# A change to a kernel

A Trainium2 kernel in raw Bass. Each change is traced through the code before it is run; then its result is given, and at the end why.

## The inputs

From the reference program:

~~~python
kernel_name = 'mk_decoder_preln_d1_seqx_r8_d09ab9'
~~~

The reference program's inputs, by name, type and shape:

~~~text
x: float32 [32, 64, 256]
ctx_512: float32 [32, 64, 64]
L0_attn_ln_q_g: float32 [256]
L0_attn_ln_q_b: float32 [256]
L0_attn_Wq: float32 [256, 256]
L0_attn_bq: float32 [256]
L0_attn_ln_kv_g: float32 [256]
L0_attn_ln_kv_b: float32 [256]
L0_attn_Wkv: float32 [256, 512]
L0_attn_bkv: float32 [512]
L0_attn_ln_h_g: float32 [16]
L0_attn_ln_h_b: float32 [16]
L0_attn_Wo: float32 [256, 256]
L0_attn_bo: float32 [256]
L0_xattn_Wq: float32 [2048, 256]
L0_xattn_w_kc_q: float32 [16, 128, 192]
L0_xattn_w_kc_kv: float32 [16, 128, 64]
L0_xattn_W_qr: float32 [16, 192, 64]
L0_xattn_W_kr: float32 [16, 64, 64]
L0_xattn_Wo: float32 [256, 2048]
L0_ffn_Wr: float32 [256, 8]
L0_ffn_Wg: float32 [8, 256, 256]
L0_ffn_Wu: float32 [8, 256, 256]
L0_ffn_Wd: float32 [8, 256, 256]
~~~

## The kernel

This version passes the check below. Parts that the changes do not touch are left out, as marked.

~~~python
from contextlib import ExitStack
import numpy as np
import concourse.bass as bass
from concourse import mybir
F32 = mybir.dt.float32
F32R = mybir.dt.float32r
I32 = mybir.dt.int32
ALU = mybir.AluOpType
ACT = mybir.ActivationFunctionType
AX = mybir.AxisListType.X
EPS = 1e-5
B, S, D = 32, 64, 256
P = 128
NT = B * S // P
KD = D // P
H, HD = 16, 16
NP = H // 2
VW = 2 * HD + 2
XH, XK, XC, XQ = 16, 128, 64, 192
HQ = XQ // 2
E, F = 8, 256
KF = F // P
def constants():
# ... lines 24 to 46 left out
    sel = np.zeros((P, 4, P))
# ... lines 48 to 53 left out
    c["before"] = np.tile((i[None, :] < i[:, None]).astype(np.float64).reshape(1, -1), (P, 1))
    c["power"] = np.tile(np.array([[-0.5, -0.5, 0.5, 0.5] + [-0.5] * 32]), (P, 1))
    return {k: np.ascontiguousarray(v, dtype=np.float32) for k, v in c.items()}
class Waits:
    def __init__(self, engine):
        self.engine, self.passed = engine, {}
    def wait_ge(self, sem, n):
        if n > self.passed.get(sem.name, 0):
            self.engine.wait_ge(sem, n)
            self.passed[sem.name] = n
class Space:
    def __init__(self, nc, start):
        self.nc, self.at = nc, start
    def __call__(self, name, shape, dt=F32):
        t = self.nc.alloc_sbuf_tensor_at(name, shape, dt, offset=self.at)
        self.at += (4 * int(np.prod(shape[1:])) + 31) // 32 * 32
        assert self.at <= 229300, (name, self.at)
# ... lines 71 to 96 left out
def decoder(nc, a, const_dram, const_at, out):
    with ExitStack() as ctx:
        ctx.enter_context(nc.allow_non_contiguous_dma(reason="small parameter vectors"))
        sem = lambda name: ctx.enter_context(nc.semaphore(name))
        bank = [ctx.enter_context(nc.psum_tensor(f"bank{i}", [P, 512], F32)) for i in range(8)]
        keep = Space(nc, 16512)
        x = keep("x", [P, NT * D])
        cst = keep("cst", [P, const_at["_"]])
        C = lambda name: cst[:, const_at[name][0]:const_at[name][1]]
        sel = keep("sel", [16, 4, P], F32R)
        stat = keep("stat", [P, 4, 6])
        mv = keep("mv", [P, 4, 2])
        rstd = keep("rstd", [P, 4])
        small = keep("small", [P, 4])
        top = keep("top", [P, 4])
# ... lines 112 to 117 stand in the diff
        ihl = keep("ihl", [P, 16], F32R)
        invT = keep("invT", [16, P], F32R)
        ssb = [keep(f"ssb{i}", [P, 512]) for i in range(2)]
        ex = [keep(f"ex{i}", [P, 512]) for i in range(2)]
        xhat = keep("xhat", [P, 4, D])
        xth = keep("xth", [P, KD, 512], F32R)
        xtl = keep("xtl", [P, KD, 512], F32R)
        ident = C("ident")
        s1 = Space(nc, keep.at)
        yr = [Space(nc, s1.at)("yr0", [P, 2, 512])]
        w1 = s1("w1", [P, KD, 3 * D])
        w1h, w1l = s1("w1h", [P, KD, 3 * D], F32R), s1("w1l", [P, KD, 3 * D], F32R)
# ... lines 130 to 147 left out
        kept_at = s1.at
        wo1 = s1("wo1", [P, KD, D])
        borow = s1("borow", [P, D])
        qT = [s1(f"qT{i}", [P, 2, 256]) for i in range(2)]
        kbd = [s1(f"kbd{i}", [P, 2, 4, P]) for i in range(2)]
        vbd = [s1(f"vbd{i}", [P, 4, NP * VW]) for i in range(2)]
# ... lines 154 to 156 left out
        w2 = Space(nc, keep.at)
        wbh = w2("wbh", [P, KD, 2, XH * HQ], F32R)
        wbl = w2("wbl", [P, KD, 2, XH * HQ], F32R)
        assert w2.at <= kept_at
        wqk = w2("wqk", [P, 4, 2, 3, P])
        w2.at = max(w2.at, keep.at + 4 * 4 * E * KD * F)
# ... lines 163 to 180 left out
        rotated_at = a2.at
        m4 = [[a2(f"m{i}_{n}", [P, 512]) for n in range(4)] for i in range(2)]
        rope = [[a2(f"r{i}_{n}", [P, 512]) for n in range(2)] for i in range(6)]
        queries_at = a2.at
        qc = a2("qc", [P, NP, 512])
        rd = [a2(f"rd{i}", [P, 512]) for i in range(2)]
        s3 = Space(nc, keep.at)
        wgh, wgl = s3("wgh", [P, E, KD, F], F32R), s3("wgl", [P, E, KD, F], F32R)
        wuh, wul = s3("wuh", [P, E, KD, F], F32R), s3("wul", [P, E, KD, F], F32R)
        assert s3.at <= w2.at - 4 * NP * D
        s4 = Space(nc, w2.at)
# ... lines 192 to 197 left out
        assert s4.at <= third
# ... lines 199 to 202 left out
        s5 = Space(nc, max(s4.at, rotated_at))
        raw = [s5(f"raw{i}", [P, 3, KD, F]) for i in range(3)]
        assert s5.at <= queries_at
        wdh, wdl = s5("wdh", [P, E, KF, D], F32R), s5("wdl", [P, E, KF, D], F32R)
        d_cst, d_x0, d_x1, d_w1, d_ln = sem("d_cst"), sem("d_x0"), sem("d_x1"), sem("d_w1"), sem("d_ln")
        d_brow, d_hcol, d_wo1, d_stage = sem("d_brow"), sem("d_hcol"), sem("d_wo1"), sem("d_stage")
        d_ctx, d_wr, d_out = sem("d_ctx"), sem("d_wr"), sem("d_out")
        d_raw = [sem(f"d_raw{i}") for i in range(3)]
        s_phase = sem("phase")
        s_sel, s_zero, s_ones = sem("sel_made"), sem("vbd_zero"), sem("vbd_ones")
        s_bwide, s_w1, s_kcol, s_bias, s_crow, s_csplit = (
            sem("bwide_made"), sem("w1_split"), sem("kcol_made"), sem("bias_rows"), sem("crow_made"), sem("crow_split"))
        s_w1h, s_crh = sem("w1_high"), sem("crow_high")
        s_cvps, s_cvT, s_obps, s_borow = sem("value_bias_T"), sem("cvT_made"), sem("out_bias"), sem("borow_made")
        s_stat, s_mv, s_var, s_top, s_rstd, s_xhat = (
            sem("stat"), sem("mv"), sem("var"), sem("top"), sem("rstd"), sem("xhat"))
        s_xhatT, s_xth, s_xtl, s_hrow = sem("xhatT"), sem("xth"), sem("xtl"), sem("hrow")
        s_qk, s_qkb, s_p2, s_p3, s_p01, s_rotg, s_rotv = (
            sem("qk"), sem("qkb"), sem("p2"), sem("p3"), sem("p01"), sem("rot_g"), sem("rot_v"))
# ... lines 222 to 230 stand in the diff
            sem("keysT_ps"), sem("keysT"), sem("fold_ps"), sem("fold_high"), sem("fold_low"), sem("woT_ps"), sem("woT_a"), sem("woT_v"))
        c_wqk0, c_fps, c_fb = sem("wqk_zero"), sem("fold2_ps"), sem("fold2")
        c_kvc, c_kvt, c_kvr, c_kvbd, c_kvTp, c_kvT = (
            sem("kv_c"), sem("kvt"), sem("kvr"), sem("kvbd"), sem("kvbdT_ps"), sem("kvbdT"))
        c_stat, c_mv, c_var, c_rstd, c_xhat, c_xhatT, c_xth, c_xtl = (
            sem("c_stat"), sem("c_mv"), sem("c_var"), sem("c_rstd"), sem("c_xhat"), sem("c_xhatT"), sem("c_xth"), sem("c_xtl"))
        c_proj, c_rm, c_ropeG, c_ropeV, c_lat, c_qb = (
            sem("c_proj"), sem("c_rm"), sem("c_ropeG"), sem("c_ropeV"), sem("c_lat"), sem("c_qb"))
        c_S, c_ssb, c_ssbT, c_maxs, c_mh, c_ml, c_maxTT, c_maxT, c_shift, c_ex = (
            sem("c_S"), sem("c_ssb"), sem("c_ssbT"), sem("c_maxs"), sem("c_mhigh"), sem("c_mlow"), sem("c_maxTT"), sem("c_maxT"),
            sem("c_shift"), sem("c_ex"))
        c_sums, c_inv, c_ih, c_il, c_ctxv, c_invTT, c_invT, c_spread, c_rd, c_cn, c_co, c_xc = (
            sem("c_sums"), sem("c_inv"), sem("c_ihigh"), sem("c_ilow"), sem("c_ctxv"), sem("c_invTT"), sem("c_invT"),
            sem("c_spread"), sem("c_rd"), sem("c_norm"), sem("c_out"), sem("c_x"))
        e_hi, e_we, e_wd, e_wrh, e_wrl = sem("e_whigh"), sem("e_we"), sem("e_wd"), sem("e_wrh"), sem("e_wrl")
        e_log, e_emax, e_elog, e_exp, e_cmpa, e_cmpb, e_rank, e_top2, e_esum, e_ew = (
            sem("e_logits"), sem("e_emax"), sem("e_elog"), sem("e_exp"), sem("e_cmpa"), sem("e_cmpb"), sem("e_rank"),
            sem("e_top2"), sem("e_esum"), sem("e_ew"))
        e_proj, e_silu, e_gu, e_hh, e_hlG, e_hlV, e_down, e_acc = (
            sem("e_proj"), sem("e_silu"), sem("e_gu"), sem("e_hhigh"), sem("e_hlowG"), sem("e_hlowV"), sem("e_down"), sem("e_acc"))
        def mm(e, o, l, r, start, stop):
            return e.matmul(o, l, r, start=start, stop=stop, skip_group_check=True)
        def mm3(e, o, lh, ll, rh, rl, start, stop):
            mm(e, o, lh, rh, start, False)
            mm(e, o, lh, rl, False, False)
            return mm(e, o, ll, rh, False, stop)
        def transposes(e, pairs):
            for o, i in pairs:
                last = e.transpose(o, i, ident)
            return last
        tile = lambda t, n=1: x[:, t * D:(t + n) * D]
        x3 = x[:, :].rearrange("p (t d) -> p t d", d=D)
        half_cols = lambda c: slice(256 * (c % 2), 256 * (c % 2) + 256)
        cols = lambda c, t: slice(256 * (c % 2) + t * P, 256 * (c % 2) + (t + 1) * P)
        wide = lambda v: v[:, :].rearrange("p (h o) -> p h o", o=1).broadcast_to([P, 64, HD])
        qk_pair = qkb[:, :, :].rearrange("p t (h f two) -> p (t h) f two", f=8, two=2)
        qk_even, qk_odd = qk_pair[:, :, :, 0], qk_pair[:, :, :, 1]
        rot_c = C("rotc").rearrange("p (o f) -> p o f", o=1).broadcast_to([P, 64, 8])
        rot_s = C("rots").rearrange("p (o f) -> p o f", o=1).broadcast_to([P, 64, 8])
# ... lines 270 to 276 stand in the diff
        heads = lambda v: v.rearrange("p (n w) -> p n w", w=VW)
        wqk_rows = {(0, 0): [(0, 96)], (1, 0): [(96, 128)], (1, 1): [(0, 64)], (2, 1): [(64, 128)],
                    (2, 2): [(0, 32)], (3, 2): [(32, 64), (64, 128)]}
        ON_V = (1, 4, 7, 10, 11)
        def on_v(n):
            return sum(q <= n for q in ON_V)
        def wait_rope(w, blk, n):
            if n in ON_V:
                w.wait_ge(c_ropeV, 5 * blk + on_v(n))
            else:
                w.wait_ge(c_ropeG, 7 * blk + n + 1 - on_v(n))
        def wait_rope_free(w, blk, n):
            if n >= 0:
                wait_rope(w, blk, n)
            elif blk:
                wait_rope(w, blk - 1, n + 12)
# ... lines 293 to 345 stand in the diff
                    transposes(e, [(bank[0][:, k * 256 + t * P:k * 256 + (t + 1) * P], an[:, t, k * P:(k + 1) * P])
                                   for k in range(KD) for t in range(2)]).then_inc(s_anT, 1)
                elif s == 4:
                    w.wait_ge(s_aT, c + 1)
                    w.wait_ge(d_wo1, 16)
                    w.wait_ge(s_qkb, min(2 * c + 6, 16))
                    w.wait_ge(s_resid, c)
                    if c >= 6:
                        w.wait_ge(s_fold, 6 if c == 6 else 16)
                    for t in range(2):
                        for k in range(KD):
                            last = mm(e, bank[2][:, t * 256:(t + 1) * 256], aT[:, k, t * P:(t + 1) * P], wo1[:, k, :], k == 0, k == KD - 1)
                    last.then_inc(s_po, 1)
            def normed_T(c, s):
                if s == 1:
# ... lines 361 to 363 left out
                    w.wait_ge(s_keys, 2 * c - 2)
                    transposes(e, [(bank[0][:, k * 256 + t * P:k * 256 + (t + 1) * P], xhat[:, t, k * P:(k + 1) * P])
                                   for k in range(KD) for t in range(2)]).then_inc(s_xhatT, 1)
            def project_rotate(c, s):
                if s in (5, 7):
# ... lines 369 to 382 left out
                    mm(e, o[:, :], onesr[0:1, :], crh[0:1, :], False, False)
                    mm(e, o[:, :], onesr[0:1, :], crl[0:1, :], False, True).then_inc(s_qk, 1)
            def head_norm(c, s):
# ... lines 386 to 395 left out
                elif s in (6, 7):
# ... lines 397 to 401 left out
                    else:
                        w.wait_ge(s_keys, 2 * c + 1)
# ... lines 404 to 443 left out
            def outputs_T(g):
# ... lines 445 to 449 left out
                w.wait_ge(s_ex, 32)
# ... lines 451 to 517 left out
            def latents(blk, g, pair):
                n = 8 * blk + 2 * g + pair
                wait_rope(w, blk, 3 * g + pair + 1)
                wait_rope(w, blk, 3 * g + pair)
# ... lines 522 to 536 left out
            def cross_scores(blk, b):
# ... lines 538 to 542 left out
                mm(e, bank[2 + b % 2][:, :], kvbdT[:, b, :], qc[:, :, b * 64:(b + 1) * 64], True, True).then_inc(c_S, 1)
            def scores_T(blk, b):
# ... lines 545 to 547 left out
                transposes(e, [(bank[6][:, q * P:(q + 1) * P], ssb[b % 2][:, q * P:(q + 1) * P]) for q in range(4)]).then_inc(c_ssbT, 1)
# ... lines 549 to 555 left out
            def max_T(blk, b):
# ... lines 557 to 561 left out
                e.transpose(mrow_cross, mhl[:, :].bitcast(F32), ident).then_inc(c_maxTT, 1)
            def shift(blk, b):
# ... lines 564 to 567 left out
            def contexts(blk, b):
# ... lines 569 to 571 left out
                mm(e, bank[b % 2][:, :], kvbd[:, b, :], ex[b % 2][:, :], True, True).then_inc(c_ctxv, 1)
            def spread_a(blk, b):
                i = 8 * blk + b
                w.wait_ge(c_il, i + 1)
                e.transpose(bank[4][0:16, 0:P], ihl[:, :].bitcast(F32), ident).then_inc(c_invTT, 1)
# ... lines 577 to 606 left out
            def norm_T(blk, m):
                k, half = divmod(m, 2)
# ... lines 609 to 613 left out
                transposes(e, [(bank[7][:, 256 + t * P:256 + (t + 1) * P], xhat[:, 2 * half + t, k * P:(k + 1) * P]) for t in range(2)]).then_inc(c_xhatT, 1)
# ... lines 615 to 671 left out
            def down(blk, n):
                i = 8 * blk + n
                p2 = n % 2
# ... lines 675 to 677 left out
                for half in range(2):
                    w.wait_ge(e_acc, 2 * i - 1 + half)
                    for t in range(2):
                        for k in range(KF):
                            at = slice((2 * half + t) * P, (2 * half + t + 1) * P)
# ... lines 683 to 702 left out
        def vector(e):
# ... lines 704 to 733 left out
            def normed_T(c, s):
                if s == 1:
                    at = half_cols(c)
                    w.wait_ge(s_xth, c + 1)
                    w.wait_ge(s_proj, c - 1)
                    e.tensor_tensor(xtl[:, :, at], two_halves(bank[0]), xth[:, :, at].bitcast(F32), ALU.subtract).then_inc(s_xtl, 1)
# ... lines 740 to 742 left out
                    e.tensor_scalar(hrow[c % 2][:, 2:4], rstd[:, 2:4], 4.0, None, ALU.mult).then_inc(s_hrow, 1)
            def project_rotate(c, s):
                if s == 8:
                    w.wait_ge(s_qkb, 2 * c + 2)
                    w.wait_ge(s_rotg, c)
                    e.tensor_tensor(pv[3], qk_odd, rot_c, ALU.mult).then_inc(s_p3, 1)
                    e.tensor_tensor(pv[0], qk_even, rot_c, ALU.mult)
                elif s == 9:
                    e.tensor_tensor(pv[1], qk_odd, rot_s, ALU.mult).then_inc(s_p01, 1)
                    w.wait_ge(s_p01, c + 1)
                    w.wait_ge(s_ynT, 2 * c - 2)
                    e.tensor_tensor(yr_pair[c % 2][:, :, :, 0], pv[0], pv[1], ALU.subtract).then_inc(s_rotv, 1)
            def head_norm(c, s):
                y3 = yr_head[c % 2]
                if s == 0:
                    w.wait_ge(s_rotv, c + 1)
                    w.wait_ge(s_rotg, c + 1)
                    e.tensor_reduce(hsum[:, :], y3, AX, ALU.add).then_inc(s_hsum, 1)
                elif s == 1:
                    w.wait_ge(s_hsum, c + 1)
                    e.scalar_tensor_tensor(y3, wide(hsum), -1.0 / HD, y3, ALU.mult, ALU.add).then_inc(s_cent, 1)
                elif s == 3:
                    w.wait_ge(s_sq, c + 1)
                    e.tensor_reduce(hvar[:, :], sq[:, :, :].rearrange("p t (h d) -> p (t h) d", d=HD), AX, ALU.add).then_inc(s_hss, 1)
                    w.wait_ge(s_hss, c + 1)
                    w.wait_ge(s_hrow, c + 1)
                    for t in range(2):
                        last = e.tensor_scalar(hvar[:, 32 * t:32 * t + 32], hvar[:, 32 * t:32 * t + 32], hrow[c % 2][:, t:t + 1], EPS, ALU.mult, ALU.add)
                    last.then_inc(s_hvar, 1)
                elif s == 4:
                    w.wait_ge(s_hvar, c + 1)
                    e.tensor_scalar(newton[:, :].bitcast(I32), hvar[:, :].bitcast(I32), 1, None, ALU.logical_shift_right).then_inc(s_newt, 1)
                    e.tensor_scalar(half_v[:, :], hvar[:, :], -0.5, None, ALU.mult)
                    w.wait_ge(s_newt, 11 * c + 1)
                    e.tensor_scalar(hstd[:, :].bitcast(I32), newton[:, :].bitcast(I32), -1.0, float(0x5f3759df), ALU.mult, ALU.add).then_inc(s_newt, 1)
                if s in (4, 5):
                    for n in (0, 1) if s == 4 else (2,):
                        w.wait_ge(s_newt, 11 * c + 2 + 3 * n)
                        e.tensor_tensor(newton[:, :], hstd[:, :], hstd[:, :], ALU.mult).then_inc(s_newt, 1)
                        w.wait_ge(s_newt, 11 * c + 3 + 3 * n)
                        e.tensor_tensor(newton[:, :], newton[:, :], half_v[:, :], ALU.mult).then_inc(s_newt, 1)
                        w.wait_ge(s_newt, 11 * c + 4 + 3 * n)
                        e.scalar_tensor_tensor(hstd[:, :], newton[:, :], 1.5, hstd[:, :], ALU.add, ALU.mult).then_inc(s_newt, 1)
                if s == 5:
                    w.wait_ge(s_newt, 11 * c + 11)
                    for t in range(2):
                        last = e.tensor_scalar(hstd[:, 32 * t:32 * t + 32], hstd[:, 32 * t:32 * t + 32], hrow[c % 2][:, 2 + t:3 + t], None, ALU.mult)
                    last.then_inc(s_yn2, 1)
# ... lines 791 to 809 stand in the diff
                        o4 = heads(bank[6 + t][:, 0:NP * VW])
                        w.wait_ge(s_av, 4 * c + 4)
                        e.reciprocal(rden[:, t, :].rearrange("p (n w) -> p n w", w=2), o4[:, :, 2 * HD:VW]).then_inc(s_rden, 1)
                        w.wait_ge(s_rden, 2 * c + t + 1)
                        w.wait_ge(s_anT, c)
                        last = e.tensor_tensor(
                            an[:, t, :].rearrange("p (n h d) -> p n h d", n=NP, h=2), o4[:, :, 0:2 * HD].rearrange("p n (h d) -> p n h d", h=2),
                            rden[:, t, :].rearrange("p (n h o) -> p n h o", n=NP, o=1).broadcast_to([P, NP, 2, HD]), ALU.mult)
                    last.then_inc(s_an, 1)
                elif s == 5:
                    w.wait_ge(s_po, c + 1)
                    w.wait_ge(s_xb, c + 1)
                    e.tensor_tensor(tile(2 * c, 2), bank[2][:, :], tile(2 * c, 2), ALU.add).then_inc(s_resid, 1)
            def weights():
                w.wait_ge(d_cst, 16)
                w.wait_ge(d_ln, 64)
                for n in range(2):
                    for k in range(KD):
                        last = e.tensor_scalar(bwide[:, n, k, :], C("ones"), lncol[:, 2 * n + 1, k:k + 1], None, ALU.mult)
# ... lines 829 to 831 left out
                for k in range(KD):
                    for n, lo, hi in ((0, 0, D), (2, D, 3 * D)):
                        e.tensor_scalar(w1h[:, k, lo:hi], w1[:, k, lo:hi], lncol[:, n, k:k + 1], None, ALU.mult).then_inc(s_w1h, 1)
                        done += 1
                        w.wait_ge(s_w1h, done)
                        last = e.scalar_tensor_tensor(w1l[:, k, lo:hi], w1[:, k, lo:hi], lncol[:, n, k:k + 1], w1h[:, k, lo:hi].bitcast(F32),
                                                      ALU.mult, ALU.subtract)
                last.then_inc(s_w1, 1)
                w.wait_ge(d_hcol, 256)
                for n in range(2):
                    last = e.tensor_scalar(kcol[:, n, :], hcol[:, :], C("parity")[:, n:n + 1], None, ALU.mult)
# ... lines 843 to 850 left out
                e.tensor_tensor(crl[:, :], crow[:, 0:512], crh[:, :].bitcast(F32), ALU.subtract)
# ... lines 852 to 855 left out
            def queries_fold(hp):
                for k in range(KD):
                    src = bank[1 + k][:, 0:2 * XQ].rearrange("p (g t q) -> p g t q", g=2, t=2)
                    at = lambda v: v[:, k, :, 2 * hp * HQ:(2 * hp + 2) * HQ].rearrange("p t (g q) -> p g t q", g=2)
                    w.wait_ge(s_fh, 2 * hp + k + 1)
                    e.tensor_tensor(at(wbl), src, at(wbh).bitcast(F32), ALU.subtract).then_inc(s_fold, 1)
            def first_norm(s):
# ... lines 863 to 878 left out
                elif s in (7, 8):
# ... lines 880 to 882 left out
                    e.tensor_tensor(xtl[:, :, half_cols(c)], two_halves(bank[0]), xth[:, :, half_cols(c)].bitcast(F32), ALU.subtract).then_inc(s_xtl, 1)
# ... lines 884 to 950 left out
            def scores_T(blk, b):
                i = 8 * blk + b
                w.wait_ge(c_ssbT, i + 1)
                e.tensor_reduce(maxs[:, :], segments(bank[6]), AX, ALU.max).then_inc(c_maxs, 1)
                w.wait_ge(c_maxs, i + 1)
                w.wait_ge(c_maxTT, i)
                e.tensor_copy(mhl[:, 0:8], maxs[:, :]).then_inc(c_mh, 1)
                w.wait_ge(c_mh, i + 1)
                e.tensor_tensor(mhl[:, 8:16], maxs[:, :], mhl[:, 0:8].bitcast(F32), ALU.subtract).then_inc(c_ml, 1)
            def max_T(blk, b):
# ... lines 961 to 963 left out
                e.tensor_copy(maxT[:, :], mrow_cross).then_inc(c_maxT, 1)
# ... lines 965 to 968 left out
            def split_inverse(blk, b):
# ... lines 970 to 974 left out
                e.tensor_tensor(ihl[:, 8:16], inv[:, :], ihl[:, 0:8].bitcast(F32), ALU.subtract).then_inc(c_il, 1)
# ... lines 976 to 980 left out
            def normalise(blk, b):
# ... lines 982 to 984 left out
                e.tensor_tensor(qc[:, :, b * 64:(b + 1) * 64], bank[b % 2][:, :].rearrange("p (n s) -> p n s", s=S),
                                rd[b % 2][:, :].rearrange("p (n s) -> p n s", s=S), ALU.mult).then_inc(c_cn, 1)
# ... lines 987 to 1008 left out
            def norm_T(blk, m):
                k, half = divmod(m, 2)
                at = slice(256 * half, 256 * half + 256)
                w.wait_ge(c_xth, 4 * blk + m + 1)
                e.tensor_tensor(xtl[:, k, at], bank[7][:, 256:512], xth[:, k, at].bitcast(F32), ALU.subtract).then_inc(c_xtl, 1)
# ... lines 1014 to 1020 left out
            for blk in range(4):
# ... lines 1022 to 1025 left out
                for s in range(10):
# ... lines 1027 to 1031 left out
                    if blk == 3 and s == 8:
# ... lines 1033 to 1035 left out
                        e.tensor_tensor(wrl[:, :, :], wr[:, :, :], wrh[:, :, :].bitcast(F32), ALU.subtract).then_inc(e_wrl, 1)
# ... lines 1037 to 1040 left out
            def route(blk):
                l3 = bank[6][:, 0:4 * E].rearrange("p (t n) -> p t n", n=E)
                w.wait_ge(e_log, blk + 1)
                e.tensor_reduce(emax[:, :], l3, AX, ALU.max).then_inc(e_emax, 1)
                w.wait_ge(e_emax, blk + 1)
                e.tensor_tensor(ew[:, :, :], l3, per_tile(emax), ALU.subtract).then_inc(e_elog, 1)
            def route_top(blk):
# ... lines 1048 to 1054 left out
                e.tensor_tensor(cmpb[:, :, :, :], cmpb[:, :, :, :], before, ALU.mult).then_inc(e_cmpb, 1)
# ... lines 1056 to 1058 left out
                e.tensor_reduce(rank[:, :, :], cmpa[:, :, :, :], AX, ALU.add).then_inc(e_rank, 1)
                w.wait_ge(e_rank, blk + 1)
                e.scalar_tensor_tensor(ew[:, :, :], rank[:, :, :], 2.0, ew[:, :, :], ALU.is_lt, ALU.mult).then_inc(e_top2, 1)
                w.wait_ge(e_top2, blk + 1)
                e.tensor_reduce(esum[:, :], ew[:, :, :], AX, ALU.add).then_inc(e_esum, 1)
# ... lines 1064 to 1066 left out
                e.tensor_tensor(ew[:, :, :], ew[:, :, :], per_tile(esum), ALU.mult).then_inc(e_ew, 1)
            def gate_up(blk, n):
                i = 8 * blk + n
                p2 = n % 2
                for f in range(KF):
# ... lines 1072 to 1077 left out
                    e.tensor_tensor(gu[f][:, :], bank[2 + f][:, :], sg[f][:, :], ALU.mult).then_inc(e_gu, 1)
                    if f:
                        w.wait_ge(e_hh, 2 * i + 2)
                        e.tensor_tensor(hhl[p2][:, f, :], gu[f][:, :], hhh[p2][:, f, :].bitcast(F32), ALU.subtract).then_inc(e_hlV, 1)
            def down(blk, n):
                i = 8 * blk + n
                w.wait_ge(e_ew, blk + 1)
                for half in range(2):
                    w.wait_ge(e_down, 2 * i + half + 1)
                    w.wait_ge(e_acc, 2 * i - 1 + half)
                    for t in range(2):
                        tt = 2 * half + t
# ... lines 1090 to 1092 left out
            def down_weights(n):
                w.wait_ge(e_hi, 7 + n if n < 3 else 3 * n + 3)
                e.tensor_tensor(wdl[:, n, :, :], raw[n % 3][:, 2, :, :], wdh[:, n, :, :].bitcast(F32), ALU.subtract).then_inc(e_wd, 1)
# ... lines 1096 to 1116 left out
            for blk in range(4):
# ... lines 1118 to 1129 left out
                if blk < 3:
                    w.wait_ge(e_proj, 32 * (blk + 1))
                    for k in range(KD):
                        w.wait_ge(c_xth, 16 + 2 * blk + k + 1)
                        e.tensor_tensor(xtl[:, k, :], bank[6 + k][:, :], xth[:, k, :].bitcast(F32), ALU.subtract).then_inc(c_xtl, 1)
# ... lines 1135 to 1138 left out
        def scalar(e):
# ... lines 1140 to 1146 left out
            e.activation(sel[:, :, :], C("sel").rearrange("p (x c) -> p x c", x=4)[0:16], ACT.Copy).then_inc(s_sel, 1)
            e.activation(selp[:, :, :], C("sel").rearrange("p (x c) -> p x c", x=4)[0:16], ACT.Copy, scale=-1.0).then_inc(s_sel, 1)
            def normed_T(c, s):
                if s == 1:
                    w.wait_ge(s_xhatT, c + 1)
                    w.wait_ge(s_proj, c - 1)
                    e.activation(xth[:, :, half_cols(c)], two_halves(bank[0]), ACT.Copy).then_inc(s_xth, 1)
            def project_rotate(c, s):
                if s in (5, 7):
# ... lines 1156 to 1159 left out
                    e.activation(qkb[:, t, :], bank[1 + t][:, :], ACT.Copy).then_inc(s_qkb, 1)
            def head_norm(c, s):
                p2 = c % 2
                if s == 2:
                    w.wait_ge(s_cent, c + 1)
                    w.wait_ge(s_hss, c)
                    e.activation(sq[:, :, :], yr[p2][:, :, :], ACT.Square).then_inc(s_sq, 1)
                elif s == 3:
                    w.wait_ge(s_proj, c + 1)
                    w.wait_ge(s_av, 4 * c - 4)
                    w.wait_ge(s_ones, 2)
                    for b in range(4):
                        r, t = slice(64 * (b % 2), 64 * (b % 2) + 64), b // 2
                        for h2 in range(2):
                            last = e.activation(
                                heads(vbd[p2][64 * h2:64 * h2 + 64, b, :])[:, :, HD * h2:HD * h2 + HD],
                                bank[1][r, t * D:(t + 1) * D].rearrange("p (n h d) -> p n h d", n=NP, h=2)[:, :, h2, :], ACT.Copy)
                    last.then_inc(s_val, 1)
                elif s in (6, 7):
                    t = s - 6
                    w.wait_ge(s_ynT, 2 * c + t + 1)
                    w.wait_ge(s_S, 4 * c - 4)
                    w.wait_ge(d_hcol, 256)
                    e.activation(qT[p2][:, :, t * P:(t + 1) * P], bank[0][:, 0:256].rearrange("p (t n) -> p t n", t=2), ACT.Identity,
                                 bias=hcol[:, 1:2], scale=hcol[:, 0:1])
                    w.wait_ge(s_kcol, 1)
                    for h2 in range(2):
                        last = e.activation(
# ... lines 1188 to 1209 stand in the diff
                    w.wait_ge(s_po, c)
                    e.activation(aT[:, :, :], two_halves(bank[0]), ACT.Copy).then_inc(s_aT, 1)
            def keys_T(n):
                w.wait_ge(s_kTp, n + 1)
                if n < 8:
                    e.activation(wqrT[:, n, :], bank[1][0:XC, 0:4 * HQ], ACT.Copy).then_inc(s_kT, 1)
                else:
                    e.activation(wkrT[:, 8 * (n - 8):8 * (n - 8) + 8, :], bank[1][0:XC, :].rearrange("p (h d) -> p h d", d=XC), ACT.Copy).then_inc(s_kT, 1)
            def queries_fold(hp):
                for k in range(KD):
                    src = bank[1 + k][:, 0:2 * XQ].rearrange("p (g t q) -> p g t q", g=2, t=2)
                    w.wait_ge(s_fps, 2 * hp + k + 1)
# ... lines 1222 to 1226 left out
                    e.activation(wbh[:, k, :, 2 * hp * HQ:(2 * hp + 2) * HQ].rearrange("p t (g q) -> p g t q", g=2), src, ACT.Copy).then_inc(s_fh, 1)
            def first_norm(s):
                if s in (7, 8):
# ... lines 1230 to 1232 left out
                    e.activation(xth[:, :, half_cols(c)], two_halves(bank[0]), ACT.Copy).then_inc(s_xth, 1)
            def outputs(g):
                if g % 2 == 0:
                    w.wait_ge(s_wops, g + 1)
                    w.wait_ge(s_fold, 16)
                    e.activation(woT[:, 2 * g:2 * g + 2, :], bank[1][:, :].rearrange("p (h n) -> p h n", h=2), ACT.Copy).then_inc(s_woA, 1)
            for part, c, s in self_schedule():
# ... lines 1240 to 1249 left out
                elif part == "out_bias":
                    w.wait_ge(s_cvps, 1)
                    e.activation(cvT[:, :, :], bank[6][:, 0:2 * P].rearrange("p (k c) -> p k c", k=KD), ACT.Copy).then_inc(s_cvT, 1)
# ... lines 1253 to 1263 left out
            for j in range(3):
                for two in range(2):
                    n = 2 * j + two
                    w.wait_ge(c_fps, n + 1)
                    for h in (j, j + 1):
                        src = bank[n][:, :].rearrange("p (g t x d) -> p g t x d", g=2, t=2, x=2)[:, :, :, h - j, :]
                        at = slice(64 * (h % 2), 64 * (h % 2) + 64)
# ... lines 1271 to 1275 left out
            for g in range(4):
                n = 6 + g
                w.wait_ge(c_fps, n + 1)
                e.activation(wop[:, 2 * g:2 * g + 2, :], bank[n % 8][:, :].rearrange("p (q n) -> p q n", q=2), ACT.Copy).then_inc(c_fb, 1)
            e.drain().then_inc(s_phase, 1)
            def latents(blk, g, pair):
# ... lines 1282 to 1284 left out
                e.activation(qc[:, 2 * g + pair, :], bank[4 + pair][:, :], ACT.Copy).then_inc(c_qb, 1)
            def context_diag_T(blk):
                w.wait_ge(c_kvTp, blk + 1)
                w.wait_ge(c_S, 8 * blk)
                for n in range(2):
                    e.activation(kvbdT[:, 4 * n:4 * n + 4, :], bank[6 + n][:, :].rearrange("p (b c) -> p b c", c=P), ACT.Copy).then_inc(c_kvT, 1)
            def copy_cross(blk, b):
# ... lines 1292 to 1294 left out
                e.activation(ssb[b % 2][:, :], bank[2 + b % 2][:, :], ACT.Copy).then_inc(c_ssb, 1)
            def spread_b(blk, b):
# ... lines 1297 to 1299 left out
                e.activation(rd[b % 2][:, :], bank[5][:, :], ACT.Copy).then_inc(c_rd, 1)
            def cross_attention(blk, s):
# ... lines 1302 to 1305 left out
                if s <= 7:
# ... lines 1307 to 1311 left out
                    e.activation(ex[s % 2][:, :], bank[2 + s % 2][:, :], ACT.Exp, scale=1.0).then_inc(c_ex, 1)
            def norm_T(blk, m):
                k, half = divmod(m, 2)
                w.wait_ge(c_xhatT, 4 * blk + m + 1)
                w.wait_ge(c_proj, 24 * (blk + 1))
                e.activation(xth[:, k, 256 * half:256 * half + 256], bank[7][:, 256:512], ACT.Copy).then_inc(c_xth, 1)
            def weights_high(n, m):
                hi = (wgh, wuh, wdh)[m]
                w.wait_ge(d_raw[n % 3], 48 * (n // 3 + 1))
                e.activation(hi[:, n, :, :], raw[n % 3][:, m, :, :], ACT.Copy).then_inc(e_hi, 1)
# ... lines 1322 to 1342 left out
            def gate_up(blk, n):
                i = 8 * blk + n
                for f in range(KF):
# ... lines 1346 to 1350 left out
                    e.activation(hhh[n % 2][:, f, :], gu[f][:, :], ACT.Copy).then_inc(e_hh, 1)
            w.wait_ge(s_phase, 15)
            w.wait_ge(e_elog, 1)
            e.activation(ew[:, :, :], ew[:, :, :], ACT.Exp).then_inc(e_exp, 1)
            for n in range(3):
                weights_high(n, 2)
            for blk in range(4):
# ... lines 1358 to 1362 left out
                if blk < 3:
                    w.wait_ge(e_proj, 32 * (blk + 1))
                    for k in range(KD):
                        w.wait_ge(c_xhatT, 16 + 2 * blk + k + 1)
                        e.activation(xth[:, k, :], bank[6 + k][:, :], ACT.Copy).then_inc(c_xth, 1)
                    w.wait_ge(e_elog, blk + 2)
                    e.activation(ew[:, :, :], ew[:, :, :], ACT.Exp).then_inc(e_exp, 1)
            e.drain().then_inc(s_phase, 1)
        def gpsimd(e):
# ... lines 1372 to 1376 left out
            for t in vbd:
                e.tensor_copy(t[:, :, :].rearrange("p b (n w) -> p (b n) w", w=VW)[:, :, 2 * HD:VW],
                              C("half").rearrange("p (o w) -> p o w", o=1).broadcast_to([P, 4 * NP, 2])).then_inc(s_ones, 1)
# ... lines 1380 to 1385 left out
            def project_rotate(c, s):
                if s == 8:
                    w.wait_ge(s_qkb, 2 * c + 2)
                    e.tensor_tensor(pv[2], qk_even, rot_s, ALU.mult).then_inc(s_p2, 1)
# ... lines 1390 to 1419 left out
            def context(blk):
# ... lines 1421 to 1423 left out
                e.tensor_tensor(kvr[:, :, :], ctxs[:, :, :], spread_over("kvc", 0, XC), ALU.mult).then_inc(c_kvc, 1)
                w.wait_ge(c_kvr, blk)
                e.tensor_tensor(kvt[:, :, 0:hc], ctxs[:, :, hc:XC], spread_over("kvs", 0, hc), ALU.mult)
                e.tensor_tensor(kvt[:, :, hc:XC], ctxs[:, :, 0:hc], spread_over("kvs", hc, XC), ALU.mult).then_inc(c_kvt, 1)
# ... lines 1428 to 1447 left out
            def weights_low(n, m):
                hi, lo = ((wgh, wgl), (wuh, wul))[m]
                w.wait_ge(e_hi, 2 * n + m + 1 if n < 3 else 3 * n + m + 1)
                e.tensor_tensor(lo[:, n, :, :], raw[n % 3][:, m, :, :], hi[:, n, :, :].bitcast(F32), ALU.subtract).then_inc(e_we, 1)
# ... lines 1452 to 1469 left out
            for blk in range(4):
                for n in range(E):
# ... lines 1472 to 1474 left out
                    e.tensor_tensor(hhl[n % 2][:, 0, :], gu[0][:, :], hhh[n % 2][:, 0, :].bitcast(F32), ALU.subtract).then_inc(e_hlG, 1)
# ... lines 1476 to 1546 left out
def kernel(**inputs):
# ... lines 1548 to 1556 left out
    parts, at, n = [], {}, 0
    for name, c in constants().items():
        at[name] = (n, n + c.shape[1])
# ... lines 1560 to 1566 left out
~~~

## The check

Each version is built for the chip and then run in the instruction-level simulator with its race detector on. The run must end, and the outputs must be finite and agree with the reference within bounds. A version can fail by a data race, a semaphore race, a deadlock, NaN or inf, wrong values, a read of memory that it has not written, or a refusal by the build. The simulator fills memory that was never written with NaN and refuses most reads of bytes that still belong to an earlier tile.

## Change 1, to the kernel above

~~~diff
--- before.py
+++ after.py
@@ -112,6 +112,7 @@
         hrow = [keep(f"hrow{i}", [P, 4]) for i in range(2)]
         maxT = keep("maxT", [16, P], F32R)
         maxs = keep("maxs", [P, 8])
+        nmax = [keep(f"nmax{i}", [P, 8]) for i in range(2)]
         mhl = keep("mhl", [P, 16], F32R)
         selp = keep("selp", [16, 4, P], F32R)
         inv = keep("inv", [P, 8])
@@ -222,9 +223,8 @@
         s_hsum, s_cent, s_sq, s_proj, s_val, s_hss, s_hvar = (
             sem("hsum"), sem("centred"), sem("sq"), sem("proj"), sem("values"), sem("hss"), sem("hvar"))
         s_newt, s_yn2, s_yn, s_ynT, s_keys = sem("newton"), sem("hscale"), sem("yn"), sem("ynT"), sem("keys")
-        s_S, s_ssb, s_ssbT, s_maxs, s_mh, s_ml, s_maxTT, s_maxT, s_shift, s_ex, s_av = (
-            sem("S"), sem("ssb"), sem("ssbT"), sem("maxs"), sem("mhigh"), sem("mlow"), sem("maxTT"), sem("maxT"),
-            sem("shift"), sem("ex"), sem("av"))
+        s_S, s_maxs, s_nmax, s_ex, s_exT, s_exs, s_av = (
+            sem("S"), sem("maxs"), sem("nmax"), sem("ex"), sem("exT"), sem("exs"), sem("av"))
         s_rden, s_an, s_xb, s_anT, s_aT, s_po, s_resid = (
             sem("rden"), sem("an"), sem("xb"), sem("anT"), sem("aT"), sem("attn_out"), sem("resid"))
         s_kTp, s_kT, s_fps, s_fh, s_fold, s_wops, s_woA, s_woV = (
@@ -270,7 +270,6 @@
         pv = [q[:, :].rearrange("p (h f) -> p h f", f=8) for q in prod]
         yr_pair = [y[:, :, :].rearrange("p t (h f two) -> p (t h) f two", f=8, two=2) for y in yr]
         yr_head = [y[:, :, :].rearrange("p t (h d) -> p (t h) d", d=HD) for y in yr]
-        mrow_self = bank[6][0:16, NP * VW:NP * VW + P]
         mrow_cross = bank[7][0:16, 0:P]
         segments = lambda b: b[:, :].rearrange("p (n l) -> p n l", l=64)
         two_halves = lambda b: b[:, :].rearrange("p (k n) -> p k n", k=KD)
@@ -293,53 +292,43 @@
         X_ADDS = {(0, 0): 1, (0, 1): 2, (1, 0): 3, (1, 1): 4, (2, 1): 5, (3, 1): 6}
         def tensor(e):
             w = Waits(e)
-            def scores(c, j):
-                n, r, p2 = 4 * c + j, slice(32 * j, 32 * j + 32), c % 2
-                w.wait_ge(s_keys, 2 * c + 2)
+            def scores(c, u):
+                n, p2, (tt, pair) = 4 * c + u, c % 2, divmod(u, 2)
+                w.wait_ge(s_keys, 2 * c + pair + 1)
                 w.wait_ge(s_ex, n - 1)
-                for tt in range(2):
-                    for b in range(4):
-                        last = mm(e, bank[3 + j % 2][:, (tt * 4 + b) * 64:(tt * 4 + b + 1) * 64], kbd[p2][r, tt, b, :],
-                                  qT[p2][r, tt, b * 64:(b + 1) * 64], tt == 0 and b == 0, tt == 1 and b == 3)
+                for j in range(4):
+                    r = slice(32 * j, 32 * j + 32)
+                    for b in range(2 * pair, 2 * pair + 2):
+                        at = 64 * (b % 2)
+                        last = mm(e, bank[3 + u % 2][at:at + 64, j * P:(j + 1) * P], qT[p2][r, tt, b * 64:(b + 1) * 64], kbd[p2][r, tt, b, :], True, True)
                 last.then_inc(s_S, 1)
-            def values(c, j):
-                w.wait_ge(s_ex, 4 * c + j + 1)
+            def weights_T(c, u):
+                n = 4 * c + u
+                w.wait_ge(s_ex, n + 1)
+                w.wait_ge(s_exs, n)
+                transposes(e, [(bank[5][:, q * P:(q + 1) * P], ex[u % 2][:, q * P:(q + 1) * P]) for q in range(4)]).then_inc(s_exT, 1)
+            def values(c, u):
+                n, (tt, pair) = 4 * c + u, divmod(u, 2)
+                w.wait_ge(s_exs, n + 1)
                 w.wait_ge(s_val, c + 1)
                 w.wait_ge(s_an, c)
-                for tt in range(2):
-                    for b in range(4):
-                        n = tt * 4 + j
-                        last = mm(e, bank[6 + b // 2][64 * (b % 2):64 * (b % 2) + 64, n * VW:(n + 1) * VW],
-                                  ex[j % 2][:, (tt * 4 + b) * 64:(tt * 4 + b + 1) * 64], vbd[c % 2][:, b, n * VW:(n + 1) * VW], True, True)
+                for j in range(4):
+                    for b in range(2 * pair, 2 * pair + 2):
+                        at, h = 64 * (b % 2), tt * 4 + j
+                        last = mm(e, bank[6 + pair][at:at + 64, h * VW:(h + 1) * VW], ssb[u % 2][:, j * P + at:j * P + at + 64],
+                                  vbd[c % 2][:, b, h * VW:(h + 1) * VW], True, True)
                 last.then_inc(s_av, 1)
             def attention(c, s):
-                if s == 1:
-                    scores(c, 0)
-                elif s and s % 2 == 0:
-                    j = s // 2 - 1
-                    n = 4 * c + j
-                    w.wait_ge(s_ssb, n + 1)
-                    w.wait_ge(s_maxs, n)
-                    transposes(e, [(bank[5][:, q * P:(q + 1) * P], ssb[j % 2][:, q * P:(q + 1) * P]) for q in range(4)]).then_inc(s_ssbT, 1)
-                    if j:
-                        values(c, j - 1)
-                    if j < 3:
-                        scores(c, j + 1)
-                    w.wait_ge(s_ml, n + 1)
-                    w.wait_ge(s_maxT, n)
-                    e.transpose(mrow_self, mhl[:, :].bitcast(F32), ident).then_inc(s_maxTT, 1)
-                elif s >= 3:
-                    j = (s - 3) // 2
-                    n = 4 * c + j
-                    w.wait_ge(s_maxT, n + 1)
-                    w.wait_ge(s_sel, 2)
-                    for q in range(4):
-                        last = mm(e, bank[3 + j % 2][:, q * P:(q + 1) * P], sel[:, q, :], maxT[:, :], False, q == 3)
-                    last.then_inc(s_shift, 1)
+                u = s // 2
+                if s % 2 == 0:
+                    if u < 4:
+                        scores(c, u)
+                    if u:
+                        weights_T(c, u - 1)
+                elif u:
+                    values(c, u - 1)
             def attention_out(c, s):
-                if s == 1:
-                    values(c, 3)
-                elif s == 3:
+                if s == 3:
                     w.wait_ge(s_an, c + 1)
                     w.wait_ge(s_keys, min(2 * c + 4, 16))
                     w.wait_ge(s_xtl, 10 if c == 7 else min(c + 4, 8))
@@ -791,19 +780,14 @@
                     w.wait_ge(s_yn2, c + 1)
                     e.tensor_tensor(y3, y3, wide(hstd), ALU.mult).then_inc(s_yn, 1)
             def attention(c, s):
-                if s and s % 2 == 0:
-                    j = s // 2 - 1
-                    n = 4 * c + j
-                    w.wait_ge(s_ssbT, n + 1)
-                    e.tensor_reduce(maxs[:, :], segments(bank[5]), AX, ALU.max).then_inc(s_maxs, 1)
+                if s % 2 == 0 and s < 8:
+                    u = s // 2
+                    n = 4 * c + u
+                    w.wait_ge(s_S, n + 1)
+                    e.tensor_reduce(maxs[:, :], segments(bank[3 + u % 2]), AX, ALU.max).then_inc(s_maxs, 1)
                     w.wait_ge(s_maxs, n + 1)
-                    w.wait_ge(s_maxTT, n)
-                    e.tensor_copy(mhl[:, 0:8], maxs[:, :]).then_inc(s_mh, 1)
-                    w.wait_ge(s_mh, n + 1)
-                    e.tensor_tensor(mhl[:, 8:16], maxs[:, :], mhl[:, 0:8].bitcast(F32), ALU.subtract).then_inc(s_ml, 1)
-                    w.wait_ge(s_maxTT, n + 1)
-                    w.wait_ge(s_shift, n)
-                    e.tensor_copy(maxT[:, :], mrow_self).then_inc(s_maxT, 1)
+                    w.wait_ge(s_ex, n - 1)
+                    e.tensor_scalar(nmax[u % 2][:, :], maxs[:, :], -0.25, None, ALU.mult).then_inc(s_nmax, 1)
             def attention_out(c, s):
                 if s == 2:
                     for t in range(2):
@@ -1188,22 +1172,20 @@
                             kbd[p2][:, :, 2 * t:2 * t + 2, 64 * h2:64 * h2 + 64], bank[0][:, 256:512].rearrange("p (t b l) -> p t b l", t=2, b=2),
                             ACT.Identity, bias=kcol[:, h2, 1:2], scale=kcol[:, h2, 0:1])
                     last.then_inc(s_keys, 1)
-            def copy_scores(c, j):
-                n = 4 * c + j
-                w.wait_ge(s_S, n + 1)
-                w.wait_ge(s_ssbT, n - 1)
-                e.activation(ssb[j % 2][:, :], bank[3 + j % 2][:, :], ACT.Copy).then_inc(s_ssb, 1)
             def attention(c, s):
-                if s == 1:
-                    copy_scores(c, 0)
-                elif s and s % 2 == 0 and s < 8:
-                    copy_scores(c, s // 2)
-                elif s >= 3 and s % 2:
-                    j = (s - 3) // 2
-                    n = 4 * c + j
-                    w.wait_ge(s_shift, n + 1)
-                    w.wait_ge(s_av, n - 1)
-                    e.activation(ex[j % 2][:, :], bank[3 + j % 2][:, :], ACT.Exp, scale=0.25).then_inc(s_ex, 1)
+                u = s // 2
+                n = 4 * c + u
+                if s % 2 and u < 4:
+                    w.wait_ge(s_nmax, n + 1)
+                    w.wait_ge(s_exT, n - 1)
+                    for h in range(8):
+                        last = e.activation(ex[u % 2][:, h * 64:(h + 1) * 64], bank[3 + u % 2][:, h * 64:(h + 1) * 64], ACT.Exp,
+                                            bias=nmax[u % 2][:, h:h + 1], scale=0.25)
+                    last.then_inc(s_ex, 1)
+                elif s % 2 == 0 and u:
+                    w.wait_ge(s_exT, n)
+                    w.wait_ge(s_av, n - 2)
+                    e.activation(ssb[(u - 1) % 2][:, :], bank[5][:, :], ACT.Copy).then_inc(s_exs, 1)
             def attention_out(c, s):
                 if s == 3:
                     w.wait_ge(s_anT, c + 1)
~~~

### Trace

1. Hunks in order.
- H1: adds `nmax[0..1]`, [P, 8] fp32, in `keep`.
- H2: drops `s_ssb, s_ssbT, s_mh, s_ml, s_maxTT, s_maxT, s_shift`; adds `s_nmax, s_exT, s_exs`.
- H3: drops `mrow_self` (bank 6).
- H4, tensor: `scores` swaps operands, loops over row strips j into `bank[3 + u % 2]`; new `weights_T` (`ex` to bank 5); `values` reads `ssb`, writes `bank[6 + pair]`; new step schedule; `values(c, 3)` leaves `attention_out`.
- H5, vector: max straight from bank 3/4 into `maxs`, then `nmax`.
- H6, scalar: eight Exp per unit with bias `nmax`; copy of bank 5 into `ssb`.

2. Space. `nmax` adds 2 × 32 = 64 bytes to `keep`, shifting all later spaces equally. The total cannot be formed, since most allocations are left out.

3. Shapes in `scores`. For c=0, u=0: tt=0, pair=0, b in 0,1. `lhsT = qT[0][32j:32j+32, 0, b*64:(b+1)*64]` is K=32, M=64. `rhs = kbd[0][r, 0, b, :]` is K=32, N=128. The output `bank[3][at:at+64, j*128:(j+1)*128]` is 64 × 128 and starts at partition 0 or 64. Both operands start at 32j. u=3: tt=1, b in 2,3, bank 4. All 128 partitions × 512 columns are written per unit. Every matmul has `True, True`, so each overwrites its own block and nothing accumulates onto cleared bits.

4. Do the row tiles share a bank? Before the change one call used a single strip, `r = slice(32 * j, 32 * j + 32)` with j fixed, so all eight matmuls into `bank[3 + j % 2]` came from one row tile, and the next call, with another row tile, went to the other bank. After the change the loop is `for j in range(4): r = slice(32 * j, 32 * j + 32)` and all eight matmuls go to `bank[3 + u % 2]`. Unrolled for u=0:
- j=0, b=0: row tile 0, partitions 0–63, columns 0–127.
- j=0, b=1: row tile 0, partitions 64–127, columns 0–127.
- j=1, b=0: row tile 32, partitions 0–63, columns 128–255.
- j=1, b=1: row tile 32, partitions 64–127; then row tiles 64 and 96 likewise.
The first and third write the same bank and quadrants 0–1 from different row tiles. No `wait_ge` stands inside the loops; only `last` increments `s_S`. The Trainium skill, "TensorE: Matmul & The Clock Gate", states that matmuls on distinct row groups run concurrently, starting a few nanoseconds apart. The Trainium skill, "PSUM — Partial Sum Buffer", states that different row tiles may not access one bank at the same time, that software must synchronise them, and that two writes from different row tiles of one tiling mode into one bank × quadrant raise the collision error; different columns do not help. Program order of start and finish does not keep them from overlapping. Finding: a PSUM bank conflict in the first call, `scores(0, 0)`, and in all 32 calls, on every schedule.

5. Key wait. `w.wait_ge(s_keys, 2 * c + pair + 1)`. The scalar `head_norm` step t writes `qT[p2][:, :, t*P:(t+1)*P]` and `kbd[p2][:, :, 2t:2t+2, ...]`, then increments `s_keys` once. pair=0 reads b=0,1: `qT` columns 0–127 and `kbd` b 0,1, which is t=0, count 2c+1. pair=1 needs t=1, count 2c+2. c=7, pair=1 gives 16, the final count. The producer side `w.wait_ge(s_S, 4 * c - 4)` covers all scores of chunk c−2, the last reader of that parity. Closed.

6. Banks 3/4 reuse. `scores` n waits `s_ex >= n - 1`, the Exp of unit n−2, the last reader of that bank; that Exp waited `s_nmax >= n - 1`, which follows the reduce of unit n−2. The reduce waits `s_S >= n + 1`; the Exp waits `s_nmax >= n + 1`, so vector and scalar never read the bank together. n=0: waits at −1 are skipped by `Waits`. n=31: `s_ex >= 30`, `s_S >= 32`.

7. `maxs` and `nmax`. `w.wait_ge(s_maxs, n + 1)` orders the reduce before `tensor_scalar`. `nmax[u % 2]` is written before its first read through `s_nmax`, and its overwrite waits `s_ex >= n - 1`. Is the next reduce's write of `maxs` ordered after the `tensor_scalar` of unit n that reads it? Reduce n+1 waits `s_S >= n + 2`; scores n+1 waits only `s_ex >= n`, which implies `s_nmax >= n`, one short. The removed block had `w.wait_ge(s_mh, n + 1)` and the chain through `s_ml` and `s_maxTT`. What remains is queue order on one engine for a write after a read. Whether other vector steps with waits fall between depends on `self_schedule`, which is left out. This is a possible second race, met at n=1 at the earliest.

8. `ex`, bank 5, `ssb`. Exp n waits `s_exT >= n - 1`, the transposes of unit n−2, last reader of `ex[u % 2]`. `weights_T` n waits `s_ex >= n + 1` and `s_exs >= n` (copy of unit n−1 out of bank 5). The scalar copy at even s with u≥1 has n = 4c+u and serves unit n−1: `s_exT >= n` is right, and `s_av >= n - 2` is `values` of unit n−3, the previous reader of `ssb[(u - 1) % 2]`. `values` n waits `s_exs >= n + 1`. Counts agree at n=0, 5 and 31.

9. Deadlock? Tensor order: s0 scores0; s2 scores1, T0; s3 values0; s4 scores2, T1; s5 values1; s6 scores3, T2; s7 values2; s8 T3; s9 values3. Scalar: s1 Exp0, s2 copy0, s3 Exp1, through s7 Exp3, s8 copy3. Each wait names work of an earlier or equal step. The old branch `j = (s - 3) // 2` needed s=9 for j=3, so s reaches 9. Totals of `s_ex`, `s_S`, `s_av` remain 4 per chunk, matching `s_ex >= 32` and `s_av >= 4 * c + 4`. The tensor stream formerly waited `s_sel >= 2` here; the cross-attention use comes after `s_phase` drains, in lines left out.

10. Arithmetic. Segment h of 64 columns is one head's keys (j, h2) for the query on that partition; the bias −0.25·max with scale 0.25 gives the shifted exponent. Transposing block q=j puts (h2, key) on partitions and (b%2, query) on columns, so `ssb[:, j*P+at : +64]` matches `vbd[:, b, h*VW:(h+1)*VW]` with h = tt*4+j, as in the old index. These matmuls have K=128, a single row tile. Any mask lies in no printed line of either version. Values are consistent.

11. Weighing. Shapes, counts and arithmetic hold. Step 4 is certain on every schedule and occurs in the first `scores` call, ahead of the possible `maxs` race of step 7; both are of one kind. The forecast is failure by a data race: unsynchronised writes from four row tiles into PSUM bank 3. The remaining doubt is whether the builder refuses this first or the detector accepts queue order.

Verdict before the run: it fails with a data race (chance of passing: 22 in 100).

### Result

The version failed with a data race.

~~~text
PsumBankConflict: PSUM bank conflict (core 0): PE WRITE(bank3) and the earlier PE WRITE(bank3) both use PSUM bank 3, partitions 0-31, and nothing orders them: the earlier instruction is PE instruction #69 and engine PE is only synchronized with PE instructions through #56. PSUM collision: two Tensor Engine matmuls from different row tiles (stationary operands at SBUF partitions 0 and 32, tiling mode 32x64) write the same PSUM bank quadrant (partitions 0-63 and 0-63) without ordering. The PE array runs different row tiles of one tiling mode concurrently; on trn2 this is NRT error 1004 (PSUM_COLLISION) at 4 or more fp32 columns per matmul and silently wrong sums at 1-2 columns.
Prior Instruction I-267 :  PE Matmult out=[dt.float32@bank3_set:[[512, 64], [1, 128]]] in=[dt.float32@kbd0_105_set:[[1024, 32], [1, 128]], dt.float32@qT0_103_set:[[512, 32], [1, 64]]] start_tensor_calc=True stop_tensor_calc=True tile_size=(32, 64) tile_position=(0, 0) 
Current Instruction I-269 :  PE Matmult out=[dt.float32@bank3_set+128:[[512, 64], [1, 128]]] in=[dt.float32@kbd0_105_set+32768:[[1024, 32], [1, 128]], dt.float32@qT0_103_set+16384:[[512, 32], [1, 64]]] start_tensor_calc=True stop_tensor_calc=True tile_size=(32, 64) tile_position=(32, 0) 
~~~

## Trying a fix

Step 4 found this fault: I-267 and I-269 are strips j=0 and j=1 of `scores(0, 0)`, row tiles 0 and 32, in bank 3. A repair must make each strip await its predecessor's completion; step 7's `maxs` overwrite gets a wait too.

~~~diff
--- before.py
+++ after.py
@@ -226,4 +226,5 @@
         s_S, s_maxs, s_nmax, s_ex, s_exT, s_exs, s_av = (
             sem("S"), sem("maxs"), sem("nmax"), sem("ex"), sem("exT"), sem("exs"), sem("av"))
+        s_strip = sem("strip")
         s_rden, s_an, s_xb, s_anT, s_aT, s_po, s_resid = (
             sem("rden"), sem("an"), sem("xb"), sem("anT"), sem("aT"), sem("attn_out"), sem("resid"))
@@ -299,7 +300,10 @@
                 for j in range(4):
                     r = slice(32 * j, 32 * j + 32)
+                    w.wait_ge(s_strip, 3 * n + j)
                     for b in range(2 * pair, 2 * pair + 2):
                         at = 64 * (b % 2)
                         last = mm(e, bank[3 + u % 2][at:at + 64, j * P:(j + 1) * P], qT[p2][r, tt, b * 64:(b + 1) * 64], kbd[p2][r, tt, b, :], True, True)
+                    if j < 3:
+                        last.then_inc(s_strip, 1)
                 last.then_inc(s_S, 1)
             def weights_T(c, u):
@@ -785,4 +789,5 @@
                     n = 4 * c + u
                     w.wait_ge(s_S, n + 1)
+                    w.wait_ge(s_nmax, n)
                     e.tensor_reduce(maxs[:, :], segments(bank[3 + u % 2]), AX, ALU.max).then_inc(s_maxs, 1)
                     w.wait_ge(s_maxs, n + 1)
~~~

Strip j of unit n waits for 3n+j completions, and three strips of each unit increment, so strips in one bank are ordered; `s_S` still counts one per unit. Both new waits name earlier work of their own engine, so they add no deadlock. One more semaphore replaces some of those removed. The remaining risk is a fault hidden behind the first, likely in left-out schedule or bank 5 users; passing is more likely than not. Chance of passing: 70 in 100.

The patched version passed the check.

The pass confirms that the strip waits cure the bank fault; the patched version was not run on a chip. "must make each strip await its predecessor's completion" is too strong: separate banks per row tile would also do. The waits give up overlap between row tiles. At j=0 no wait is emitted: `Waits` skips it, because the count is 0 at n=0 and 3n was already passed at j=3 of the unit before. No run tested the `s_nmax` wait alone.

## Why change 1 failed

The rule is in the Trainium skill, "PSUM — Partial Sum Buffer": different row tiles of one tiling mode must not write one bank quadrant unordered, even at disjoint columns. The original kernel was protected by taking j as the argument: one row tile per call, into `bank[3 + j % 2]`, with waits (on `s_maxT` and `s_ex`) before another row tile wrote that bank. With 128 fp32 columns per matmul, above the threshold of 4, a chip would report error 1004 (not run).

The trace in hindsight. Step 4 decided it and holds. The first result settles the doubt in step 11: the build accepted the kernel, and the detector did not accept queue order between row tiles. The pass bears out steps 9 and 10 on deadlock and values. Step 7's possible race on `maxs` stays open: the first run stopped at the bank conflict, and the patched version added a wait there that no run left out. Steps 2 and 7 leaned on left-out lines and said so. Step 9 also did, for the claim that `s_phase` orders the later `sel` use; the patched version ran without a report there, but the lines are not printed.

To carry over. When a change lets small-K matmuls whose operands start at different partition strips write one bank, for example by moving the strip into an inner loop, list row tile, bank and quadrant for each matmul. Two row tiles of one tiling mode must not write one bank quadrant without a completion wait or an explicit drain between them; a separate bank for each also serves; disjoint columns and program order are not enough.
